# A change to a kernel

A Trainium2 kernel in raw Bass. Each change is traced through the code before it is run; then its result is given, and at the end why.

## The inputs

From the reference program:

~~~python
kernel_name = 'mk_adaln_d1_jaxref_r8_2db6c0'
_drawn_inputs = setup_inputs
def setup_inputs(seed: int=0):
    np.random.seed(seed)
    _w = jnp.asarray
    def _L0_attn_setup():
        import jax, jax.numpy as jnp
        import numpy as np
        BH = 32
        BW = 32
        key = jax.random.key(seed)
        k1, k2, k3, k4 = jax.random.split(key, 4)
        B, S, K, N = (2, 256, 512, 512)
        data = jax.random.normal(k1, (B, S, K), dtype=jnp.float32)
        weight = jax.random.normal(k2, (N, K), dtype=jnp.float32) * 0.02
        bias = jax.random.normal(k3, (N,), dtype=jnp.float32) * 0.02
        Nb, Kb = (N // BH, K // BW)
        block_on = jax.random.uniform(k4, (Nb, Kb)) < 0.3
        mask = jnp.repeat(jnp.repeat(block_on, BH, axis=0), BW, axis=1).astype(jnp.int32)
        return {'data': data, 'mask': mask, 'weight': weight, 'bias': bias}
    _L0_attn_in = _L0_attn_setup()
    def _L0_ffn_setup():
        import jax, jax.numpy as jnp
        import numpy as np
        DIM = 512
        HID = 1376
        R = 16
        SCALING = 32.0 / 16.0
        def _lora_linear(x, w, a, b):
            base = jnp.einsum('bsd,od->bso', x, w)
            low = jnp.einsum('bsr,or->bso', jnp.einsum('bsd,rd->bsr', x, a), b)
            return base + low * SCALING
        key = jax.random.key(seed)
        ks = jax.random.split(key, 10)
        s_in = 1.0 / np.sqrt(DIM)
        s_hid = 1.0 / np.sqrt(HID)
        return {'x': jax.random.normal(ks[0], (4, 256, DIM), jnp.float32), 'w1': jax.random.normal(ks[1], (HID, DIM), jnp.float32) * s_in, 'w3': jax.random.normal(ks[2], (HID, DIM), jnp.float32) * s_in, 'w2': jax.random.normal(ks[3], (DIM, HID), jnp.float32) * s_hid, 'lora_A1': jax.random.normal(ks[4], (R, DIM), jnp.float32) * s_in, 'lora_B1': jax.random.normal(ks[5], (HID, R), jnp.float32) * 0.02, 'lora_A3': jax.random.normal(ks[6], (R, DIM), jnp.float32) * s_in, 'lora_B3': jax.random.normal(ks[7], (HID, R), jnp.float32) * 0.02, 'lora_A2': jax.random.normal(ks[8], (R, HID), jnp.float32) * s_hid, 'lora_B2': jax.random.normal(ks[9], (DIM, R), jnp.float32) * 0.02}
    _L0_ffn_in = _L0_ffn_setup()
    _L0_c = _w((lambda *s: np.random.randn(*s).astype(np.float32) * 0.05)(2, 512))
    _L0_wmod = _w((lambda *s: np.random.randn(*s).astype(np.float32) * 0.05)(512, 6 * 512) * 512 ** (-0.5))
    _d = {'L0_attn_data': _L0_attn_in['data'], 'L0_attn_mask': _L0_attn_in['mask'], 'L0_attn_weight': _L0_attn_in['weight'], 'L0_attn_bias': _L0_attn_in['bias'], 'L0_ffn_w1': _L0_ffn_in['w1'], 'L0_ffn_w3': _L0_ffn_in['w3'], 'L0_ffn_w2': _L0_ffn_in['w2'], 'L0_ffn_lora_A1': _L0_ffn_in['lora_A1'], 'L0_ffn_lora_B1': _L0_ffn_in['lora_B1'], 'L0_ffn_lora_A3': _L0_ffn_in['lora_A3'], 'L0_ffn_lora_B3': _L0_ffn_in['lora_B3'], 'L0_ffn_lora_A2': _L0_ffn_in['lora_A2'], 'L0_ffn_lora_B2': _L0_ffn_in['lora_B2'], 'L0_c': _L0_c, 'L0_wmod': _L0_wmod}
    _x0 = _d['L0_attn_data']
    _d['L0_attn_data'] = jax.random.normal(jax.random.fold_in(jax.random.key(seed), 1), (2, 512, 512), dtype=_x0.dtype)
    del _x0
    return _d
def setup_inputs(seed=0):
    import zlib
    import numpy as np
    out = dict(_drawn_inputs(seed))
    spreads = {}
    factors = {'L0_attn_bias': 8.0}
    for name, (base, spread) in spreads.items():
        noise = np.random.default_rng([zlib.crc32(name.encode()), seed]).standard_normal(out[name].shape)
        drawn = base * np.exp(spread * noise) if base else spread * noise
        out[name] = jnp.asarray(drawn.astype(out[name].dtype))
    for name, factor in factors.items():
        out[name] = (out[name] * factor).astype(out[name].dtype)
    return out
~~~

## The kernel

This version passes the check below. Parts that the changes do not touch are left out, as marked.

~~~python
from contextlib import ExitStack
import numpy as np
import concourse.bass as bass
from concourse import mybir
P = 128
ALU = mybir.AluOpType
ACT = mybir.ActivationFunctionType
AX = mybir.AxisListType
F32 = mybir.dt.float32
F32R = mybir.dt.float32r
I32 = mybir.dt.int32
B, S, D, HID, R = 2, 512, 512, 1376, 16
BLOCK = 32
# ... lines 14 to 16 left out
KT = D // P
T = S // P
TILES = B * T
NORMS = 2 * TILES
HT = -(-HID // P)
WIDTH = [min(P, HID - j * P) for j in range(HT)]
NB = D // BLOCK
HALF = D // 2
SLOTS = 4
WARM_MATMULS = 12
RANKS = 4 * R
QUAD = 32
# ... lines 29 to 33 left out
LORA_COLS = LORA_A2 + A2_COLS
# ... lines 35 to 38 left out
def lora_start(n):
    return sum(hi - lo for i, (lo, hi) in enumerate(LORA_CUTS[0:n]) if (i in LORA_LATE) == (n in LORA_LATE))
# ... lines 41 to 49 stand in the diff
WHOLE_DVE = (0, 1)
X2_POOL = (0, 1, 2, T, T + 2)
# ... lines 52 to 63 left out
def side_jobs():
# ... lines 65 to 69 left out
        if s in STEP_TURN:
            jobs.append(("turn", STEP_TURN[s]))
# ... lines 72 to 78 stand in the diff
    with ExitStack() as ctx:
        def sb(name, shape, dt=F32, at=ctx):
            return at.enter_context(nc.sbuf_tensor(name, shape, dt))
        def sem(name):
            return ctx.enter_context(nc.semaphore(name))
        xt = sb("xt", [P, B, T, D])
        ht_hi = [sb(f"ht_hi{b}", [P, KT, S], F32R) for b in range(B)]
# ... lines 86 to 112 left out
        with ExitStack() as early:
            wa_hi, wa_lo = [None] * B, [None] * B
            for b in (1, 0):
                wa_hi[b] = sb(f"wa_hi{b}", [P, KT, D], F32R, early)
# ... lines 117 to 135 stand in the diff
            lora_raw = sb("lora_raw", [P, LORA_RAW], at=early)
            ident = sb("ident", [P, P], at=early)
# ... lines 138 to 143 stand in the diff
        up_a = ctx.enter_context(nc.psum_tensor("up_a", [P, S], F32))
        up_b = ctx.enter_context(nc.psum_tensor("up_b", [P, S], F32))
# ... lines 146 to 152 stand in the diff
        x_loaded = [[sem(f"x_loaded{b}_{t}") for t in range(T)] for b in range(B)]
# ... lines 154 to 160 stand in the diff
        wmod_gf_loaded = sem("wmod_gf_loaded")
# ... lines 162 to 164 left out
        silu_c_cleared = sem("silu_c_cleared")
        silu_c_ready = sem("silu_c_ready")
        bias_cleared = sem("bias_cleared")
# ... lines 168 to 176 left out
        wa_high_ready = [sem(f"wa_high_ready{b}") for b in range(B)]
# ... lines 178 to 183 stand in the diff
        ca_ready = sem("ca_ready")
# ... lines 185 to 191 left out
        uv_high_ready = sem("uv_high_ready")
        uv_ready = sem("uv_ready")
# ... lines 194 to 199 stand in the diff
        mod_rows_ready = sem("mod_rows_ready")
# ... lines 201 to 224 left out
        attn_out = sem("attn_out")
# ... lines 226 to 242 left out
        x2_by_dve = sem("x2_by_dve")
# ... lines 244 to 249 stand in the diff
            return uv_cols[:, k, 2 * b:2 * b + 1]
        def weight_parts(r):
            j, n = PIECES[r]
            if n < 2:
                half = slice(n * KT // 2, (n + 1) * KT // 2)
                src = raw[:, r % SLOTS, 0:KT * WIDTH[j]].rearrange("p (k m n) -> p k m n", k=KT // 2, m=2)
# ... lines 256 to 276 left out
        def moments_bank(b):
            return side[0] if b else up_b
        def load_gates(queue, n, b):
            dst = gate_row if n else gate_row_a[b]
            for q in range(KT):
                row = q * QUAD + b
# ... lines 283 to 287 left out
        def _(sp):
            def load_x(b):
                for t in range(T):
                    sp.dma_start(xt[:, b, t], x_rows[b, :, t]).then_inc(x_loaded[b][t], 16)
            def load_x_chunk(b, k):
                sp.dma_start(x_chunk(b, k), x_cols[b, :, k]).then_inc(xc_loaded[b][k], 16)
# ... lines 294 to 309 stand in the diff
            load_x_chunk(1, 0)
            sp.dma_start(sa_sb[:], wmod_sa).then_inc(sa_loaded, 16)
# ... lines 312 to 318 left out
            for r in range(3 * HT):
# ... lines 320 to 329 left out
                else:
                    sp.wait_ge(x_low_ready[1], r + 1)
                sp.dma_start(raw[:, r % SLOTS], ffn[r]).then_inc(raw_loaded[r % SLOTS], 16)
            for b in range(B):
                sp.wait_ge(*((down_gated, T) if b else (gates_ready, 2)))
                load_gates(sp, 1, b)
            for n in range(TILES):
                sp.wait_ge(*x2_done(n))
                sp.dma_start(out_rows[n // T, :, n % T], xt[:, n // T, n % T]).then_inc(stored, 16)
            sp.wait_ge(stored, 16 * TILES)
        @block.gpsimd
        def _(pool):
            nc.gpsimd.memset(silu_c[:], 0.0).then_inc(silu_c_cleared, 1)
            nc.gpsimd.memset(bias_sb[:], 0.0).then_inc(bias_cleared, 1)
            nc.gpsimd.memset(uv_cols[:], 0.0).then_inc(uv_cols_cleared, 1)
            nc.gpsimd.memset(f32(norm_cols[:]), 0.0).then_inc(norm_cols_cleared, 1)
            for n, power in enumerate((-0.5, 0.5)):
# ... lines 347 to 364 left out
            def x_low(k):
                pool.wait_ge(x_high_ready[1], k + 1)
                nc.gpsimd.tensor_tensor(ht_lo[1][:, k], x_chunk(1, k), f32(ht_hi[1][:, k]), ALU.subtract
                                        ).then_inc(x_low_ready[1], 1)
# ... lines 369 to 421 left out
                    add_x2(n)
# ... lines 423 to 446 stand in the diff
                act.wait_ge(gates_ready, 1)
                nc.scalar.activation(mod_rows[:], up_b[:, 0:HALF], ACT.Copy).then_inc(mod_rows_ready, 1)
            def x_high(b, k):
                act.wait_ge(xc_loaded[b][k], 16)
# ... lines 451 to 457 stand in the diff
                i = NORM_A[1]
                for t in range(T):
# ... lines 460 to 462 left out
                    nc.scalar.activation(hbuf[:, t % 2], xt[:, 1, t], ACT.Copy, accum_out=total[:, t:t + 1]
                                         ).then_inc(summed, 1)
                act.wait_ge(summed, T)
                nc.scalar.activation(total[:], total[:], ACT.Copy, scale=-1.0 / D).then_inc(summed, 1)
                act.wait_ge(summed, T + 1)
                nc.scalar.activation(moments[:, i, :, 0], total[:], ACT.Copy, scale=-1.0).then_inc(moments_ready[i], 1)
                for t in range(T):
                    if t >= 2:
                        act.wait_ge(moments_ready[i], t)
                    nc.scalar.activation(hbuf[:, t % 2], xt[:, 1, t], ACT.Square, bias=total[:, t:t + 1],
# ... lines 473 to 483 stand in the diff
                nc.scalar.activation(mod_rows[:, 0:P], gate_bank(n)[:, 0:P], ACT.Abs, scale=2.0
                                     ).then_inc(gate_abs_ready, 1)
            def high(q):
                act.wait_ge(turned, q + 1)
                act.wait_ge(cols_ready, 1)
                act.wait_ge(attn_out, T)
# ... lines 490 to 496 left out
            def modulate_tile(t):
                act.wait_ge(turned, KT + t + 1)
                act.wait_ge(cols_ready, 1)
                src = side[SIDE[("turn", t)] % 2]
                for k in range(KT):
                    last = nc.scalar.activation(
                        work[:, t, k * P:(k + 1) * P], src[:, k * P:(k + 1) * P], ACT.Identity,
                        bias=shift[:, k, 1:2], scale=one_plus[:, k, 1:2])
# ... lines 505 to 513 left out
            def weight_high(r):
                act.wait_ge(merged, r + 1)
                src, dst, _ = weight_parts(r)
                nc.scalar.activation(dst, src, ACT.Copy).then_inc(w_high_ready, 1)
            def lora_high(n):
                lo, hi = LORA_CUTS[n]
# ... lines 520 to 537 stand in the diff
            x_high(1, 1)
            x_high(1, 2)
            x_high(1, 3)
            gate_abs(0)
            lora_high(0)
            norm_rows_evacuate(0)
# ... lines 544 to 546 left out
            nc.scalar.activation(gate_row_a[0], up_b[:], ACT.Copy).then_inc(gate_copied, 1)
# ... lines 548 to 557 stand in the diff
            for q in range(KT):
                if q not in WHOLE_DVE:
                    whole(q)
            for s in range(B * HT):
# ... lines 562 to 565 left out
                nc.scalar.activation(g[0:w], up_a[0:w], ACT.Silu).then_inc(silu_ready, 1)
# ... lines 567 to 580 left out
                    modulate_tile(STEP_TURN[s])
# ... lines 582 to 587 stand in the diff
                nc.vector.bn_stats(stats[:, i, n % 2], src).then_inc(stats_ready[i], 1)
# ... lines 589 to 593 left out
            def norm(b, n, t):
                i = NORM_F[b]
                dve.wait_ge(rstd_ready[i], n + 1)
                nc.vector.tensor_scalar(work[:, t], xt[:, b, t], moments[:, i, n, 0:1], rstd[:, i, n:n + 1],
                                        ALU.subtract, ALU.mult).then_inc(normed, 1)
            def centres():
                dve.wait_ge(rstd_ready[NORM_F[0]], 2)
                nc.vector.scalar_tensor_tensor(centre[:], moments[:, NORM_F[0], 0:2, 0], -1.0, rstd[:, NORM_F[0], 0:2],
                                               ALU.mult, ALU.mult).then_inc(centre_ready, 2)
# ... lines 603 to 609 stand in the diff
                nc.vector.tensor_tensor(cols[:, :, :, 2], moments[:, NORM_A[b]], f32(cols[:, :, :, 0]), ALU.subtract
                                        ).then_inc(norm_cols_ready, 1)
            def low(q):
                dve.wait_ge(high_ready, q + 1)
                dve.wait_ge(*h_done(q))
                nc.vector.tensor_tensor(ht_lo[0][:, q], hbuf[:, q % 2], f32(ht_hi[0][:, q]), ALU.subtract
                                        ).then_inc(low_by_dve, 1)
            def whole(q):
                dve.wait_ge(high_ready, q + 1)
# ... lines 619 to 634 stand in the diff
                nc.vector.tensor_copy(shifts, up_b[:, P:2 * P].rearrange("p (k r) -> p k r", k=KT)[:, :, 0:B]
                                      ).then_inc(sa_ready, 1)
            def columns_f():
                dve.wait_ge(cols_out, 1)
                src = up_b[:, 0:HALF].rearrange("p (c v h b) -> p v h c b", c=2, v=2, h=2)
                nc.vector.tensor_copy(shift[:].rearrange("p (h c) b -> p h c b", h=2), src[:, 0, :, :, 0:B])
                nc.vector.tensor_scalar(one_plus[:].rearrange("p (h c) b -> p h c b", h=2), src[:, 1, :, :, 0:B],
                                        1.0, None, ALU.add).then_inc(cols_ready, 1)
            def mask_sum(k):
                dve.wait_ge(mask_loaded[k], 16)
                nc.vector.tensor_reduce(mask_part[:, k * NB:(k + 1) * NB],
                                        mask_sb[:, k].rearrange("p (n c) -> p n c", c=BLOCK),
                                        AX.X, ALU.add).then_inc(mask_summed, 1)
            def mask_weight(k):
                blocks = slice(k * NB, (k + 1) * NB)
                dve.wait_ge(mask_out, k + 1)
                nc.vector.tensor_scalar(block_on[:, blocks], up_a[:, blocks], 0.0, None, ALU.is_gt
                                        ).then_inc(block_on_ready, 1)
                dve.wait_ge(block_on_ready, k + 1)
                dve.wait_ge(wa_loaded[k], 16)
                tile = wa[:, k].rearrange("p (n c) -> p n c", c=BLOCK)
                nc.vector.tensor_tensor(tile, tile, block_on[:, blocks].unsqueeze(2).broadcast_to([P, NB, BLOCK]),
                                        ALU.mult).then_inc(wa_masked, 1)
            def masked_weight_low(b, k):
                dve.wait_ge(wa_high_ready[b], k + 1)
                nc.vector.scalar_tensor_tensor(wa_lo[b][:, k], wa[:, k], scale_col(b, k), f32(wa_hi[b][:, k]),
                                               ALU.mult, ALU.subtract).then_inc(wa_low_ready[b], 1)
            def uv_sum():
                dve.wait_ge(uv_out, 1)
                dve.wait_ge(bias_loaded, 16 * B)
                nc.vector.tensor_tensor(uv_rows[:], up_a[:], bias_sb[:], ALU.add).then_inc(uv_rows_ready, 1)
# ... lines 666 to 673 stand in the diff
                nc.vector.tensor_scalar(dst[:], gate_bank(n)[:, 0:P], 0.0, -0.5, ALU.is_ge, ALU.add
                                        ).then_inc(gate_sign_ready, 1)
                dve.wait_ge(gate_sign_ready, n + 1)
                nc.vector.scalar_tensor_tensor(dst[:], mod_rows[:, 0:P], 2 * GATE_MIN, dst[:], ALU.max, ALU.mult
# ... lines 678 to 685 left out
            def attn_gate(b, i):
                t = ORDER[i]
                dve.wait_ge(attn_out, b * T + i + 1)
                dve.wait_ge(rstd_ready[NORM_A[b]], T)
                if b:
                    dve.wait_ge(gate_row_loaded[0][b], 16 * KT)
                    dve.wait_ge(*x1_done(i))
                else:
                    dve.wait_ge(gate_copied, 1)
                nc.vector.scalar_tensor_tensor(mid[b * T + t], attn[b][t][:], rstd[:, NORM_A[b], t:t + 1], gate_row_a[b],
                                               ALU.mult, ALU.mult).then_inc(attn_gated, 1)
# ... lines 697 to 710 left out
            def weight_low(r):
                src, high, low_part = weight_parts(r)
                dve.wait_ge(w_high_ready, r + 1)
                nc.vector.tensor_tensor(low_part, src, f32(high), ALU.subtract).then_inc(w_ready, 1)
            def down_end(n):
# ... lines 716 to 720 left out
                nc.vector.tensor_tensor(work[:, t], acc[t][:], gate_row[:], ALU.mult).then_inc(down_gated, 1)
                if n in X2_POOL:
                    return
                dve.wait_ge(down_gated, n + 1)
# ... lines 725 to 746 stand in the diff
            masked_weight_low(1, 1)
            norm_parts(0)
            columns_sa()
            masked_weight_low(1, 2)
# ... lines 751 to 771 left out
            norm(0, 2, ORDER[2])
# ... lines 773 to 784 stand in the diff
                if s == 5:
# ... lines 786 to 826 left out
        def _(pe):
# ... lines 828 to 840 left out
            def turn(q):
# ... lines 842 to 845 left out
                elif q == 2:
                    pe.wait_ge(norm_rows_ready, 2)
                dst = turn_bank(q)
                for t in range(T):
                    last = nc.tensor.transpose(dst[:, t * P:(t + 1) * P], work[:, t, q * P:(q + 1) * P], ident[:])
                last.then_inc(turned, 1)
            def turn_tile(t):
                dst = free_side(("turn", t))
                pe.wait_ge(normed, 2 + t + 1)
# ... lines 855 to 875 stand in the diff
                                                sa_sb[:, k, q * P:(q + 1) * P], start=(k == 0), stop=(k == KT - 1))
# ... lines 877 to 882 stand in the diff
                pe.wait_ge(block_on_ready, KT)
                pe.wait_ge(wa_masked, KT)
                for k in range(KT):
                    last = nc.tensor.matmul(up_a[k * QUAD:(k + 1) * QUAD], uv_cols[:, k], wa[:, k],
                                            start=True, stop=True)
                last.then_inc(uv_out, 1)
# ... lines 889 to 903 stand in the diff
                pe.wait_ge(gate_copied, 1)
                for k in range(KT):
                    for q in range(4):
                        at = ((SHIFT_F, SCALE_F)[q // 2] - GATE_A) * D + q % 2 * HALF
                        last = nc.tensor.matmul(up_b[q * QUAD:(q + 1) * QUAD, 0:HALF], silu_c[:, k],
                                                wmod_sb[:, k, at:at + HALF], start=(k == 0), stop=(k == KT - 1))
                last.then_inc(mod_out, 1)
            def columns_f():
                pe.wait_ge(mod_rows_ready, 1)
                for c in range(2):
                    last = nc.tensor.transpose(up_b[:, c * P:(c + 1) * P], mod_rows[:, c * P:(c + 1) * P], ident[:])
                last.then_inc(cols_out, 1)
            def gate_rows(n):
                at = ((GATE_F if n else GATE_A) - GATE_A) * D
                dst = free_side(("gate", 1)) if n else up_b
# ... lines 919 to 923 left out
                for k in range(KT):
                    for q in range(KT):
                        last = nc.tensor.matmul(dst[q * QUAD:(q + 1) * QUAD, 0:P], silu_c[:, k],
# ... lines 927 to 929 left out
            def spread_gate():
                pe.wait_ge(gates_ready, 1)
                pe.wait_ge(norm_rows_ready, 1)
                for q in range(KT):
                    last = nc.tensor.matmul(up_b[:, q * P:(q + 1) * P],
                                            const[:, SELECT + q:SELECT + q + 1].broadcast_to([P, P]),
                                            gates_a[:], start=True, stop=True)
                last.then_inc(gate_spread, 1)
            def mask_blocks(k):
                blocks = slice(k * NB, (k + 1) * NB)
                pe.wait_ge(mask_summed, k + 1)
                if k:
                    pe.wait_ge(block_on_ready, k)
                nc.tensor.matmul(up_a[:, blocks], block_ones[:], mask_part[:, blocks],
# ... lines 944 to 950 stand in the diff
                else:
                    pe.wait_ge(x_low_ready[b], k + 1)
                h, w = ((ht_hi, wa_hi), (ht_hi, wa_lo), (ht_lo, wa_hi))[m]
                for t in tiles:
                    if b and k == 0 and m == 0 and t in ORDER[0:2]:
                        pe.wait_ge(attn_gated, ORDER.index(t) + 1)
                    nc.tensor.matmul(attn[b][t][:], h[b][:, k, t * P:(t + 1) * P], w[b][:, k],
                                     start=(k == 0 and m == 0), stop=False)
# ... lines 959 to 966 stand in the diff
                j, n = PIECES[r]
# ... lines 968 to 970 left out
                elif r == 1:
                    pe.wait_ge(uv_ready, 1)
                else:
                    free_side(("merge", r))
                dst = merge_bank(r)
                if n < 2:
                    pe.wait_ge(b13_ready, 2 * (j + 1))
                    for k in range(KT // 2):
                        at = LORA_A13 + (n * KT // 2 + k) * P
                        last = nc.tensor.matmul(dst[:, k * 2 * w:(k + 1) * 2 * w], parts[:, at:at + P],
                                                b13[:, :, 0:w], start=True, stop=True)
                else:
                    pe.wait_ge(parts_ready, 4 if j < 2 else len(LORA_CUTS))
                    at, b2 = LORA_A2 + (j // 2) * P, LORA_B2 + j % 2 * D
                    last = nc.tensor.matmul(dst[0:w], parts[:, at:at + w], parts[:, b2:b2 + D], start=True, stop=True)
# ... lines 986 to 1010 left out
            def down(s, t):
# ... lines 1012 to 1020 left out
                last = nc.tensor.matmul(acc[t][:], lo, down_hi[j][0:w], start=False, stop=(j == HT - 1))
                if j == HT - 1:
                    last.then_inc(down_out, 1)
            def warm(count):
                for _ in range(count):
                    nc.tensor.matmul(acc[3][:], g_hi[0][:, 0:P], g_hi[0][:], start=True, stop=True)
# ... lines 1027 to 1056 stand in the diff
            attend(1, 1, 0, first)
            attend(1, 1, 1, first)
            uv()
            attend(1, 0, 2, first)
# ... lines 1061 to 1075 left out
            for m in range(3):
                attend(1, 1, m, last_two)
            columns_f()
            for m in range(3):
# ... lines 1080 to 1089 stand in the diff
            for s in range(B * HT):
                if s == HT:
# ... lines 1092 to 1125 left out
def launch_inputs(x, mask, weight, bias, w1, w3, w2, a1, b1, a3, b3, a2, b2, c, wmod):
    def by_feature(m):
        return m.reshape(KT, P, -1).transpose(1, 0, 2)
    ffn = np.zeros((3 * HT, P, D), np.float32)
    for j, w in enumerate(WIDTH):
        both = np.stack([by_feature(up[j * P:j * P + w].T) for up in (w1, w3)], axis=2)
# ... lines 1132 to 1134 left out
    def stack(rows):
        return np.tile(rows, (RANKS // R, 1))
    lora = np.zeros((P, LORA_COLS), np.float32)
    for n, (a, b) in enumerate(((a1, b1), (a3, b3))):
        rows = slice(n * RANKS, (n + 1) * RANKS)
# ... lines 1140 to 1143 left out
        at = LORA_A2 + (j // 2) * P
        lora[(j % 2) * RANKS:(j % 2 + 1) * RANKS, at:at + w] = stack(a2[:, j * P:j * P + w])
    p = np.arange(P)
    consts = np.zeros((P, CONST_COLS), np.float32)
    consts[:, KEEP_B] = -(p // (2 * R) % 2)
    consts[:, KEEP_A] = -(p // R % 2)
    for n in range(2):
# ... lines 1151 to 1162 stand in the diff
        "mask": by_feature(mask.T),
        "weight": by_feature(weight.T),
# ... lines 1165 to 1176 stand in the diff
           L0_ffn_lora_A1, L0_ffn_lora_B1, L0_ffn_lora_A3, L0_ffn_lora_B3, L0_ffn_lora_A2, L0_ffn_lora_B2,
# ... lines 1178 to 1190 left out
    build(nc, out=out, **args)
    return run_bass_kernel_spmd(nc, [arrays], core_ids=[0]).results[0]["out"]
~~~

## The check

Each version is built for the chip and then run in the instruction-level simulator with its race detector on. The run must end, and the outputs must be finite and agree with the reference within bounds. A version can fail by a data race, a semaphore race, a deadlock, NaN or inf, wrong values, a read of memory that it has not written, or a refusal by the build. The simulator fills memory that was never written with NaN and refuses most reads of bytes that still belong to an earlier tile. The race detector takes semaphore waits and drains, with what follows from them, as order. Queue order serves between TensorE's matmuls and transposes, except in the row-tile case below; on another engine it does not order a compute instruction's write after an earlier compute instruction's read, whatever the distance. It also counts as data races, when nothing orders them, two engines on one PSUM bank and 32-partition quadrant, reads included; two matmuls from different row tiles of one tiling mode into one bank and quadrant; and two Pool instructions in which different Q7 cores both read or both write the same 16 partitions, the cores being counted from each operand's start partition. A wait on an engine's compute instruction covers its earlier compute instructions. Most reads of SBUF or PSUM bytes last written under another tensor's name are refused, padding included.

## Change 1, to the kernel above

~~~diff
--- before.py
+++ after.py
@@ -41,9 +41,11 @@
 LORA_RAW = lora_start(3) + 2 * D
 ROWS = 6
 SELECT, UV_SELECT = 0, KT
-KEEP_B = UV_SELECT + 2 * QUAD
+KEEP_B = UV_SELECT + P
 KEEP_A, KEEP_UV, HALF_ON = KEEP_B + 1, KEEP_B + 2, KEEP_B + 3
 CONST_COLS = HALF_ON + 2
+ALL_ROWS = B * ROWS
+TILE_ROWS = (T - 1) * QUAD + ALL_ROWS
 ORDER = (2, 3, 0, 1)
 NORM_A, NORM_F = (0, 2), (1, 3)
 X1_POOL = (0, 1)
@@ -72,7 +74,7 @@
     return jobs
 SIDE_JOBS = side_jobs()
 SIDE = {job: n for n, job in enumerate(SIDE_JOBS)}
-def build(nc, x, x_cols, mask, weight, bias, ffn, lora, c, wmod_ca, wmod_sa, wmod, identity, blocks, consts, out):
+def build(nc, x, x_cols, mask, weight, bias, ffn, lora, c, wmod_ca, wmod_sa, wmod, identity, consts, out):
     x_rows = x.rearrange("(b p t) d -> b p t d", b=B, p=P)
     out_rows = out.rearrange("b (p t) d -> b p t d", p=P)
     wmod_rows = wmod.rearrange("(k p) n -> p k n", p=P)
@@ -117,19 +119,18 @@
                 wa_lo[b] = sb(f"wa_lo{b}", [P, KT, D], F32R, early)
             ca_sb = sb("ca_sb", [P, KT, KT, P], at=early)
             sa_sb = sb("sa_sb", [P, KT, D], at=early)
-            uv_parts = sb("uv_parts", [2 * QUAD, D], F32R, early)
-            norm_rows = sb("norm_rows", [2 * QUAD, S], F32R, early)
+            uv_parts = sb("uv_parts", [P, D], F32R, early)
+            norm_rows = sb("norm_rows", [P, S], F32R, early)
             wmod_sb = sb("wmod_sb", [P, KT, 4 * D], at=early)
             wa = sb("wa", [P, KT, D], at=early)
             mask_sb = sb("mask_sb", [P, KT, D], I32, at=early)
             mask_part = sb("mask_part", [P, KT * NB], at=early)
             block_on = sb("block_on", [P, KT * NB], at=early)
-            ct = sb("ct", [P, KT, B], at=early)
+            ct = sb("ct", [P, KT + 1, B], at=early)
             silu_c = sb("silu_c", [P, KT, QUAD], at=early)
             uv_cols = sb("uv_cols", [P, KT, QUAD], at=early)
-            norm_cols = sb("norm_cols", [P, T, QUAD + ROWS], F32R, early)
+            norm_cols = sb("norm_cols", [P, T * (P + QUAD)], F32R, early)
             mod_rows = sb("mod_rows", [P, HALF], at=early)
-            gates_a = sb("gates_a", [P, P], at=early)
             block_ones = sb("block_ones", [P, P], at=early)
             hbuf = sb("hbuf", [P, 2, S], at=early)
             const = sb("const", [P, CONST_COLS], at=early)
@@ -138,6 +139,7 @@
         weight_tiles(range(1, HT), ctx)
         bias_sb = gate_row
         uv_rows = g
+        gates_a = block_ones
         mid = [wa[:, t] for t in range(T)] * B
         gate_row_a = [mask_sb[:, b].bitcast(F32) for b in range(B)]
         acc = [ctx.enter_context(nc.psum_tensor(f"acc{t}", [P, D], F32)) for t in range(T)]
@@ -146,7 +148,8 @@
         side = [ctx.enter_context(nc.psum_tensor(f"side{n}", [P, 512], F32)) for n in range(2)]
         attn = [[side[0], side[1], acc[0], acc[1]], [acc[2], acc[3], acc[0], acc[1]]]
         c_loaded = sem("c_loaded")
-        blocks_loaded = sem("blocks_loaded")
+        blocks_cleared = sem("blocks_cleared")
+        blocks_ready = sem("blocks_ready")
         const_loaded = sem("const_loaded")
         ident_loaded = sem("ident_loaded")
         bias_loaded = sem("bias_loaded")
@@ -154,7 +157,7 @@
         xc_loaded = [[sem(f"xc_loaded{b}_{k}") for k in range(KT)] for b in range(B)]
         mask_loaded = [sem(f"mask_loaded{k}") for k in range(KT)]
         wa_loaded = [sem(f"wa_loaded{k}") for k in range(KT)]
-        ca_loaded = [sem(f"ca_loaded{n}") for n in range(2)]
+        ca_loaded = [sem(f"ca_loaded{k}") for k in range(KT)]
         sa_loaded = sem("sa_loaded")
         wmod_ga_loaded = sem("wmod_ga_loaded")
         wmod_f_loaded = sem("wmod_f_loaded")
@@ -178,6 +181,7 @@
         wa_low_ready = [sem(f"wa_low_ready{b}") for b in range(B)]
         x_high_ready = [sem(f"x_high_ready{b}") for b in range(B)]
         x_low_ready = [sem(f"x_low_ready{b}") for b in range(B)]
+        x_first_ready = sem("x_first_ready")
         ca_out = sem("ca_out")
         ca_rows_ready = sem("ca_rows_ready")
         ca_cols_out = sem("ca_cols_out")
@@ -194,6 +198,7 @@
         deviation_ready = sem("deviation_ready")
         norm_high_ready = sem("norm_high_ready")
         norm_cols_ready = sem("norm_cols_ready")
+        norm_first_cleared = sem("norm_first_cleared")
         norm_rows_out = sem("norm_rows_out")
         norm_rows_ready = sem("norm_rows_ready")
         mod_out = sem("mod_out")
@@ -244,6 +249,13 @@
         stored = sem("stored")
         def f32(ap):
             return ap.bitcast(F32)
+        def x_high_done(b, k):
+            if b == 0:
+                return (x_high_ready[0], k) if k else (x_first_ready, 1)
+            return x_high_ready[1], k + 1
+        def norm_values(b):
+            tiles = norm_cols[:].rearrange("p (t c) -> p t c", t=T)
+            return tiles[:, :, b * ROWS:(b + 1) * ROWS]
         def x_chunk(b, k):
             return (work, raw)[b][:, k]
         def scale_col(b, k):
@@ -294,16 +306,14 @@
             def load_lora(n):
                 lo, hi = LORA_CUTS[n]
                 if n in LORA_LATE:
-                    sp.wait_ge(ca_out, 2)
+                    sp.wait_ge(ca_out, KT)
                 sp.dma_start(lora_place(n), lora[:, lo:hi]).then_inc(lora_loaded[n], 16)
             def load_mod(lo, hi, loaded):
                 sp.dma_start(wmod_sb[:, :, (lo - GATE_A) * D:(hi - GATE_A) * D], wmod_rows[:, :, lo * D:hi * D]
                              ).then_inc(loaded, 16)
             for k in range(KT):
                 sp.dma_start(mask_sb[:, k], mask[:, k]).then_inc(mask_loaded[k], 16)
-                if k < 2:
-                    at = slice(1, KT) if k else slice(0, 1)
-                    sp.dma_start(ca_sb[:, at], wmod_ca[:, at]).then_inc(ca_loaded[k], 16)
+                sp.dma_start(ca_sb[:, k], wmod_ca[:, k]).then_inc(ca_loaded[k], 16)
                 sp.dma_start(wa[:, k], weight[:, k]).then_inc(wa_loaded[k], 16)
                 load_x_chunk(0, k)
             load_x(0)
@@ -423,24 +433,21 @@
         @block.scalar
         def _(act):
             act.dma_start(ct[:], c).then_inc(c_loaded, 16)
-            act.dma_start(block_ones[:], blocks).then_inc(blocks_loaded, 16)
+            act.wait_ge(c_loaded, 16)
+            act.wait_ge(silu_c_cleared, 1)
+            nc.scalar.activation(silu_c[:, :, 0:B], ct[:, 0:KT], ACT.Silu).then_inc(silu_c_ready, 1)
             act.dma_start(ident[:], identity).then_inc(ident_loaded, 16)
-            act.dma_start(const[:], consts).then_inc(const_loaded, 16)
             act.wait_ge(bias_cleared, 1)
             for b in range(B):
                 act.dma_start(bias_sb[2 * b + 1:2 * b + 2], bias).then_inc(bias_loaded, 16)
-            act.wait_ge(c_loaded, 16)
-            act.wait_ge(silu_c_cleared, 1)
-            nc.scalar.activation(silu_c[:, :, 0:B], ct[:], ACT.Silu).then_inc(silu_c_ready, 1)
-            def ca_evacuate(n):
-                act.wait_ge(ca_out, n + 1)
-                if n:
-                    act.wait_ge(ca_cols_out, 1)
-                rows = P if n else QUAD
-                nc.scalar.activation(mod_rows[0:rows, 0:P], up_b[0:rows, 0:P], ACT.Copy).then_inc(ca_rows_ready, 1)
+            def ca_evacuate(k):
+                act.wait_ge(ca_out, k + 1)
+                if k:
+                    act.wait_ge(ca_cols_out, k)
+                nc.scalar.activation(mod_rows[:, 0:P], up_b[:, 0:P], ACT.Copy).then_inc(ca_rows_ready, 1)
             def sa_evacuate():
                 act.wait_ge(sa_out, 1)
-                act.wait_ge(ca_cols_out, 2)
+                act.wait_ge(ca_cols_out, KT)
                 nc.scalar.activation(mod_rows[:, 0:P], up_b[:, 0:P], ACT.Copy).then_inc(sa_rows_ready, 1)
             def mod_evacuate():
                 act.wait_ge(mod_out, 1)
@@ -451,7 +458,7 @@
                 nc.scalar.activation(ht_hi[b][:, k], x_chunk(b, k), ACT.Copy).then_inc(x_high_ready[b], 1)
             def masked_weight_high(b, k):
                 act.wait_ge(wa_masked, k + 1)
-                act.wait_ge(ca_ready, 2 if k else 1)
+                act.wait_ge(ca_ready, k + 1)
                 nc.scalar.activation(wa_hi[b][:, k], wa[:, k], ACT.Identity, scale=scale_col(b, k)
                                      ).then_inc(wa_high_ready[b], 1)
             def sums():
@@ -473,11 +480,13 @@
                                          accum_out=moments[:, i, t, 1:2]).then_inc(moments_ready[i], 1)
             def norm_rows_evacuate(b):
                 act.wait_ge(norm_rows_out, b + 1)
-                at = slice(b * QUAD, b * QUAD + ROWS)
-                nc.scalar.activation(norm_rows[at], moments_bank(b)[at], ACT.Copy).then_inc(norm_rows_ready, 1)
+                if b:
+                    act.wait_ge(attn_out, T)
+                nc.scalar.activation(norm_rows[0:TILE_ROWS], moments_bank(b)[0:TILE_ROWS], ACT.Copy
+                                     ).then_inc(norm_rows_ready, 1)
             def uv_high():
                 act.wait_ge(uv_selected, 1)
-                nc.scalar.activation(uv_parts[:], up_a[0:2 * QUAD], ACT.Copy).then_inc(uv_high_ready, 1)
+                nc.scalar.activation(uv_parts[:], up_a[:], ACT.Copy).then_inc(uv_high_ready, 1)
             def gate_abs(n):
                 act.wait_ge(gate_out, n + 1)
                 act.wait_ge(*((cols_out, 1) if n else (sa_cols_out, 1)))
@@ -520,18 +529,13 @@
                 act.wait_ge(lora_loaded[n], 16)
                 nc.scalar.activation(parts[:, lo:hi], lora_place(n), ACT.Copy).then_inc(parts_high_ready, 1)
             ca_evacuate(0)
-            x_high(0, 0)
+            act.dma_start(const[:], consts).then_inc(const_loaded, 16)
             masked_weight_high(0, 0)
-            ca_evacuate(1)
-            x_high(0, 1)
-            masked_weight_high(0, 1)
-            masked_weight_high(1, 0)
-            x_high(0, 2)
-            masked_weight_high(0, 2)
-            masked_weight_high(1, 1)
-            x_high(0, 3)
-            masked_weight_high(0, 3)
-            masked_weight_high(1, 2)
+            for k in range(1, KT):
+                ca_evacuate(k)
+                x_high(0, k)
+                masked_weight_high(0, k)
+                masked_weight_high(1, k - 1)
             masked_weight_high(1, 3)
             x_high(1, 0)
             sa_evacuate()
@@ -548,10 +552,10 @@
             sums()
             mod_evacuate()
             weight_high(0)
+            norm_rows_evacuate(1)
             norm(0)
             norm(1)
             weight_high(1)
-            norm_rows_evacuate(1)
             lora_high(2)
             for q in range(KT):
                 high(q)
@@ -582,6 +586,11 @@
         @block.vector
         def _(dve):
             nc.vector.memset(f32(g_hi[0][:]), 1.0).then_inc(warm_ready, 1)
+            nc.vector.memset(block_ones[:], 0.0).then_inc(blocks_cleared, 1)
+            dve.wait_ge(blocks_cleared, 1)
+            for n in range(P // BLOCK):
+                at = slice(n * BLOCK, (n + 1) * BLOCK)
+                nc.vector.memset(block_ones[at, at], 1.0).then_inc(blocks_ready, 1)
             def moment(i, n, src):
                 if n >= 2:
                     dve.wait_ge(moments_ready[i], n - 1)
@@ -603,7 +612,10 @@
             def norm_parts(b):
                 dve.wait_ge(deviation_ready, b + 1)
                 dve.wait_ge(norm_cols_cleared, 1)
-                cols = norm_cols[:, :, b * QUAD:b * QUAD + ROWS].rearrange("p t (v c) -> p t v c", v=2)
+                if b:
+                    dve.wait_ge(norm_rows_out, 1)
+                    nc.vector.memset(f32(norm_values(0)), 0.0).then_inc(norm_first_cleared, 1)
+                cols = norm_values(b).rearrange("p t (v c) -> p t v c", v=2)
                 nc.vector.tensor_copy(cols[:, :, :, 0:2], moments[:, NORM_A[b]].unsqueeze(3).broadcast_to([P, T, 2, 2])
                                       ).then_inc(norm_high_ready, 1)
                 dve.wait_ge(norm_high_ready, b + 1)
@@ -619,16 +631,17 @@
                 nc.vector.tensor_scalar(hbuf[:, q % 2], turn_bank(q)[:], one_plus[:, q, 0:1], shift[:, q, 0:1],
                                         ALU.mult, ALU.add).then_inc(h_by_dve, 1)
             def x_low(k):
-                dve.wait_ge(x_high_ready[0], k + 1)
+                dve.wait_ge(*x_high_done(0, k))
                 nc.vector.tensor_tensor(ht_lo[0][:, k], x_chunk(0, k), f32(ht_hi[0][:, k]), ALU.subtract
                                         ).then_inc(x_low_ready[0], 1)
-            def columns_ca(n):
+            def x_first():
+                dve.wait_ge(xc_loaded[0][0], 16)
+                nc.vector.tensor_copy(ht_hi[0][:, 0], x_chunk(0, 0)).then_inc(x_first_ready, 1)
+            def columns_ca(k):
                 dve.wait_ge(uv_cols_cleared, 1)
-                dve.wait_ge(ca_cols_out, n + 1)
-                src = up_b[:, 2 * P:3 * P].rearrange("p (k r) -> p k r", k=KT)[:, 1:KT, 0:B] if n else up_b[:, P:P + B]
-                scales = uv_cols[:, :, 0:2 * B].rearrange("p k (b v) -> p k b v", v=2)[:, :, :, 0]
-                nc.vector.tensor_scalar(scales[:, 1:KT] if n else scales[:, 0], src, 1.0, None, ALU.add
-                                        ).then_inc(ca_ready, 1)
+                dve.wait_ge(ca_cols_out, k + 1)
+                scales = uv_cols[:, k, 0:2 * B].rearrange("p (b v) -> p b v", v=2)[:, :, 0]
+                nc.vector.tensor_scalar(scales, acc[2][:, k * B:(k + 1) * B], 1.0, None, ALU.add).then_inc(ca_ready, 1)
             def columns_sa():
                 dve.wait_ge(sa_cols_out, 1)
                 shifts = uv_cols[:, :, 0:2 * B].rearrange("p k (b v) -> p k b v", v=2)[:, :, :, 1]
@@ -666,8 +679,8 @@
             def uv_split():
                 dve.wait_ge(uv_high_ready, 1)
                 dve.wait_ge(const_loaded, 16)
-                nc.vector.scalar_tensor_tensor(uv_parts[:], f32(uv_parts[:]), const[0:2 * QUAD, KEEP_UV:KEEP_UV + 1],
-                                               up_a[0:2 * QUAD], ALU.mult, ALU.add).then_inc(uv_ready, 1)
+                nc.vector.scalar_tensor_tensor(uv_parts[:], f32(uv_parts[:]), const[:, KEEP_UV:KEEP_UV + 1],
+                                               up_a[:], ALU.mult, ALU.add).then_inc(uv_ready, 1)
             def gates_of(n):
                 dst = (gates_a, gates_f)[n]
                 dve.wait_ge(gate_abs_ready, n + 1)
@@ -725,22 +738,18 @@
                 nc.vector.tensor_tensor(xt[:, b, t], work[:, t], xt[:, b, t], ALU.add).then_inc(x2_by_dve, 1)
             mask_sum(0)
             mask_weight(0)
+            columns_ca(0)
+            x_first()
+            x_low(0)
             mask_sum(1)
-            columns_ca(0)
-            x_low(0)
             masked_weight_low(0, 0)
-            mask_weight(1)
-            mask_sum(2)
-            columns_ca(1)
-            x_low(1)
-            masked_weight_low(0, 1)
-            mask_weight(2)
-            mask_sum(3)
-            x_low(2)
-            masked_weight_low(0, 2)
-            mask_weight(3)
-            x_low(3)
-            masked_weight_low(0, 3)
+            for k in range(1, KT):
+                mask_weight(k)
+                columns_ca(k)
+                x_low(k)
+                if k + 1 < KT:
+                    mask_sum(k + 1)
+                masked_weight_low(0, k)
             masked_weight_low(1, 0)
             for t in range(T):
                 moment_a(0, t)
@@ -773,12 +782,13 @@
             norm(0, 3, ORDER[3])
             weight_low(0)
             weight_low(1)
-            for i in range(T):
-                attn_gate(1, i)
+            attn_gate(1, 0)
             for q in range(KT):
                 if q in WHOLE_DVE:
                     whole(q)
                 low(q)
+            for i in range(1, T):
+                attn_gate(1, i)
             lora_part(2)
             for s in range(B * HT):
                 w = WIDTH[s % HT]
@@ -855,21 +865,23 @@
                 for k in range(KT):
                     last = nc.tensor.transpose(dst[:, k * P:(k + 1) * P], work[:, t, k * P:(k + 1) * P], ident[:])
                 last.then_inc(turned, 1)
-            def rows_ca(n):
-                pe.wait_ge(ca_loaded[n], 16)
-                for k in range(KT):
-                    for q in range(1, KT) if n else (0,):
-                        last = nc.tensor.matmul(up_b[q * QUAD:(q + 1) * QUAD, 0:P], silu_c[:, k], ca_sb[:, q, k],
-                                                start=(k == 0), stop=(k == KT - 1))
+            def rows_ca(k):
+                pe.wait_ge(ca_loaded[k], 16)
+                if k:
+                    pe.wait_ge(ca_rows_ready, k)
+                for i in range(KT):
+                    last = nc.tensor.matmul(up_b[i * QUAD:(i + 1) * QUAD, 0:P], silu_c[:, i], ca_sb[:, k, i],
+                                            start=True, stop=True)
                 last.then_inc(ca_out, 1)
-            def columns_ca(n):
-                pe.wait_ge(ca_rows_ready, n + 1)
-                rows = P if n else QUAD
-                nc.tensor.transpose(up_b[:, (n + 1) * P:(n + 1) * P + rows], mod_rows[0:rows, 0:P],
-                                    ident[0:rows, 0:rows]).then_inc(ca_cols_out, 1)
+            def columns_ca(k):
+                pe.wait_ge(ca_rows_ready, k + 1)
+                if k:
+                    pe.wait_ge(ca_ready, k)
+                nc.tensor.matmul(acc[2][:, k * B:(k + 1) * B], mod_rows[:, 0:P], ct[:, KT], start=True, stop=True
+                                 ).then_inc(ca_cols_out, 1)
             def rows_sa():
                 pe.wait_ge(sa_loaded, 16)
-                pe.wait_ge(ca_ready, 2)
+                pe.wait_ge(ca_rows_ready, KT)
                 for k in range(KT):
                     for q in range(KT):
                         last = nc.tensor.matmul(up_b[q * QUAD:(q + 1) * QUAD, 0:P], silu_c[:, k],
@@ -877,6 +889,7 @@
                 last.then_inc(sa_out, 1)
             def columns_sa():
                 pe.wait_ge(sa_rows_ready, 1)
+                pe.wait_ge(ident_loaded, 16)
                 nc.tensor.transpose(up_b[:, P:2 * P], mod_rows[:, 0:P], ident[:]).then_inc(sa_cols_out, 1)
             def uv():
                 pe.wait_ge(sa_ready, 1)
@@ -889,15 +902,15 @@
             def uv_select():
                 pe.wait_ge(uv_rows_ready, 1)
                 pe.wait_ge(const_loaded, 16)
-                nc.tensor.matmul(up_a[0:2 * QUAD], const[:, UV_SELECT:UV_SELECT + 2 * QUAD], uv_rows[:],
+                nc.tensor.matmul(up_a[:], const[:, UV_SELECT:UV_SELECT + P], uv_rows[:],
                                  start=True, stop=True).then_inc(uv_selected, 1)
             def turn_moments(b):
                 pe.wait_ge(norm_cols_ready, b + 1)
                 pe.wait_ge(*((attn_gated, T) if b else (gates_ready, 1)))
                 dst = moments_bank(b)
                 for t in range(T):
-                    last = nc.tensor.transpose(dst[0:b * QUAD + ROWS, t * P:(t + 1) * P],
-                                               f32(norm_cols[:, t, 0:b * QUAD + ROWS]), ident[:])
+                    last = nc.tensor.transpose(dst[0:TILE_ROWS, t * P:(t + 1) * P],
+                                               f32(norm_cols[:, t * P:t * P + TILE_ROWS]), ident[:])
                 last.then_inc(norm_rows_out, 1)
             def mod_rows_f():
                 pe.wait_ge(wmod_f_loaded, 16)
@@ -944,7 +957,7 @@
                                  start=True, stop=True).then_inc(mask_out, 1)
             def attend(b, k, m, tiles):
                 if m == 0:
-                    pe.wait_ge(x_high_ready[b], k + 1)
+                    pe.wait_ge(*x_high_done(b, k))
                     pe.wait_ge(wa_high_ready[b], k + 1)
                 elif m == 1:
                     pe.wait_ge(wa_low_ready[b], k + 1)
@@ -959,8 +972,8 @@
             def attend_end(b):
                 pe.wait_ge(norm_rows_ready, b + 1)
                 pe.wait_ge(uv_ready, 1)
-                rows = slice(b * QUAD, b * QUAD + ROWS)
                 for t in ORDER:
+                    rows = slice(t * QUAD, t * QUAD + ALL_ROWS)
                     nc.tensor.matmul(attn[b][t][:], norm_rows[rows, t * P:(t + 1) * P], uv_parts[rows],
                                      start=False, stop=True).then_inc(attn_out, 1)
             def merge(r):
@@ -1027,30 +1040,22 @@
             every, first, last_two = range(T), range(2), range(2, T)
             pe.wait_ge(warm_ready, 1)
             warm(WARM_MATMULS)
+            pe.wait_ge(blocks_ready, P // BLOCK)
+            mask_blocks(0)
             pe.wait_ge(silu_c_ready, 1)
             rows_ca(0)
-            pe.wait_ge(blocks_loaded, 16)
-            mask_blocks(0)
-            pe.wait_ge(ident_loaded, 16)
             columns_ca(0)
-            mask_blocks(1)
-            attend(0, 0, 0, every)
-            rows_ca(1)
-            attend(0, 0, 2, every)
-            columns_ca(1)
-            attend(0, 0, 1, every)
-            mask_blocks(2)
-            attend(0, 1, 0, every)
-            attend(0, 1, 2, every)
-            attend(0, 1, 1, every)
-            mask_blocks(3)
-            attend(0, 2, 0, every)
-            attend(0, 2, 2, every)
-            attend(0, 2, 1, every)
-            attend(0, 3, 0, every)
-            attend(0, 3, 2, every)
-            rows_sa()
-            attend(0, 3, 1, every)
+            for k in range(KT):
+                attend(0, k, 0, every)
+                if k + 1 < KT:
+                    mask_blocks(k + 1)
+                    rows_ca(k + 1)
+                attend(0, k, 2, every)
+                if k + 1 < KT:
+                    columns_ca(k + 1)
+                else:
+                    rows_sa()
+                attend(0, k, 1, every)
             attend(1, 0, 0, first)
             attend(1, 0, 1, first)
             columns_sa()
@@ -1080,10 +1085,11 @@
                 attend(1, 2, m, last_two)
             pe.wait_ge(parts_ready, 2)
             merge(0)
-            for m in range(3):
-                attend(1, 3, m, last_two)
+            attend(1, 3, 0, last_two)
+            attend(1, 3, 1, last_two)
+            turn_moments(1)
+            attend(1, 3, 2, last_two)
             merge(1)
-            turn_moments(1)
             attend_end(1)
             for q in range(KT):
                 turn(q)
@@ -1151,12 +1157,16 @@
         consts[:, HALF_ON + n] = p // RANKS == n
     for q in range(KT):
         consts[q * QUAD, SELECT + q] = 1.0
-    for b in range(B):
-        rows = slice(b * QUAD, b * QUAD + ROWS)
-        consts[rows, KEEP_UV] = -(np.arange(ROWS) % 3 == 1).astype(np.float32)
-        for q in range(KT):
-            for r in range(ROWS):
-                consts[q * QUAD + 2 * b + r // 3, UV_SELECT + b * QUAD + r] = 1.0 if r // 3 else -1.0
+    for t in range(T):
+        for r in range(ALL_ROWS):
+            b, row = r // ROWS, t * QUAD + r
+            consts[row, KEEP_UV] = -float(r % 3 == 1)
+            for q in range(KT):
+                consts[q * QUAD + 2 * b + r % ROWS // 3, UV_SELECT + row] = 1.0 if r % ROWS // 3 else -1.0
+    select = np.zeros((P, 1, B), np.float32)
+    for q in range(KT):
+        for b in range(B):
+            select[q * QUAD + b, 0, b] = 1.0
     return {
         "x": x.reshape(B * S, D),
         "x_cols": x.reshape(B, P, T, KT, P).transpose(0, 4, 3, 2, 1).reshape(B, P, KT, S),
@@ -1165,12 +1175,11 @@
         "bias": bias.reshape(1, D),
         "ffn": ffn,
         "lora": lora,
-        "c": by_feature(c.T),
+        "c": np.concatenate([by_feature(c.T), select], axis=1),
         "wmod_ca": wmod[:, SCALE_A * D:GATE_A * D].reshape(KT, P, KT, P).transpose(1, 2, 0, 3),
         "wmod_sa": by_feature(wmod[:, SHIFT_A * D:SCALE_A * D]),
         "wmod": wmod,
         "identity": np.eye(P, dtype=np.float32),
-        "blocks": (p[:, None] // BLOCK == p // BLOCK).astype(np.float32),
         "consts": consts,
     }
 def kernel(L0_attn_data, L0_attn_mask, L0_attn_weight, L0_attn_bias, L0_ffn_w1, L0_ffn_w3, L0_ffn_w2,
~~~

### Trace

1. The hunks, in order.
- Constants: `KEEP_B = UV_SELECT + P` (132); `ALL_ROWS` = 12; `TILE_ROWS` = 3·32+12 = 108.
- `build` loses `blocks`.
- Buffers: `uv_parts` and `norm_rows` get 128 rows; `ct` gets a fifth slice; `norm_cols` becomes [P, 640]; `gates_a` becomes another Python name for `block_ones`.
- Semaphores: `blocks_cleared`, `blocks_ready`, four `ca_loaded`, `x_first_ready`, `norm_first_cleared`.
- Helpers `x_high_done` and `norm_values`.
- SP: four `ca_sb` loads; late lora loads wait for `ca_out` 4.
- ACT: silu first, `const` load later, four `ca_evacuate`, 108-row `norm_rows_evacuate`, the second one moved before `norm(0)`.
- DVE: memsets of `block_ones`, `x_first`, per-k `columns_ca`, a memset in `norm_parts(1)`, `attn_gate(1, 1..3)` after `low`.
- PE: per-k `rows_ca`/`columns_ca` (into `acc[2]`), `attend_end` on row tile t, `turn_moments(1)` earlier.
- Host: `consts`, `select`, `c`.

2. Who writes `block_ones` before the first read? DVE clears it, waits `blocks_cleared` 1, then sets four 32×32 blocks at partitions 0, 32, 64, 96, each adding 1. PE waits `blocks_ready` 4, then `mask_blocks(0)`. The alias shares one tensor handle, so no other tensor's name is involved. `gates_of(0)` overwrites it after `gate_abs_ready`, which follows `gate_out`, which PE signals after its mask matmuls. That chain orders both the write after read and the write after write.

3. Does the scale arithmetic hold? `wmod_ca` is [p, out, in, n], so `ca_sb[:, k, i]` is output chunk k and contraction chunk i. `rows_ca(k)` puts the partial of chunk i in rows 32i+b; M = 32 fills all 128 rows, with zeros from the cleared part of `silu_c`. `start=True` is right because each quadrant receives one term. `columns_ca` computes `mod_rows.T @ ct[:, KT]`, and `select[q * QUAD + b, 0, b] = 1.0` sums the four partials per batch. The result is [P, 2] at `acc[2][:, 2k:2k+2]`; DVE adds 1 into `uv_cols[:, k, 0]` and `[.., 2]`, which `scale_col(b, k)` reads. PE's read of `ct` follows `silu_c_ready`, which ACT signals after its wait on `c_loaded`. The values agree.

4. Banks in that path. `rows_ca(1)` overwrites `up_b` after `ca_rows_ready` 1; `ca_evacuate(1)` overwrites `mod_rows` after `ca_cols_out` 1; `columns_ca(1)` writes `acc[2]` after `ca_ready` 1, so DVE's read of the first pair is over. For k = 3 the values are 3, 3, 3. `rows_sa` waits `ca_rows_ready` 4; nothing in the new path has DVE read `up_b`, so the removed `ca_ready` wait there is not missed. Could `attend(1, 0, 0, first)` hit `acc[2]` (tile 0 of batch 1) while DVE still reads it? PE has already passed `attend(0, 3, 0)`, which needed `wa_high_ready[0]` 4, and ACT gave that only after `ca_ready` 4. No conflict remains there.

5. Deadlock walk of the early loop. PE: `mask_blocks(0)`, `rows_ca(0)`, `columns_ca(0)`. DVE: `mask_weight(0)` on `mask_out` 1, `columns_ca(0)`, `x_first`, `x_low(0)`, `mask_sum(1)`, then `masked_weight_low(0, 0)`. ACT: `ca_evacuate(0)`, `masked_weight_high(0, 0)`, `ca_evacuate(1)`. PE at k = 0: `attend(0, 0, 0)`, then `mask_blocks(1)` on `mask_summed` 2, `rows_ca(1)`, `attend(0,0,2)`, `columns_ca(1)` on `ca_rows_ready` 2, which ACT gives from `ca_out` 2 and `ca_cols_out` 1. At k = 2 the same with 3 and 4: `mask_sum(3)` follows `x_low(2)`, which needs ACT's `x_high(0, 2)`; ACT reaches that after `ca_evacuate(2)` and the k = 1 weights. At k = 3 only `rows_sa` is left. SP's first loop has no wait, and the late lora wait on `ca_out` 4 depends only on data from that loop.

6. `x_high_ready[0]` now reaches only 3. `x_high_done(0, k)` asks k for k = 1..3, which matches. A stale wait for 4 would hang, but every printed waiter was changed; the left-out lines cannot be judged. `x_first` uses `tensor_copy` into F32R, the form `norm_parts` already uses for its high part, so the split stays exact.

7. `norm_cols` geometry. Tile t's values stand at 160t+6b. The window `t * P` to `t * P + 108` gives row 32t+6b: 0, 32, 64, 96. For t = 3 the window is 384..492 and the values end at 492; no window takes another tile's values, and the rest is zero from the Pool memset. `attend_end` takes rows 32t..32t+11 of both operands. Starts of 0/32/64/96 are the row tiles that the Trainium skill allows. The four row tiles write four different banks, and tile t keeps one row tile for both batches, so shared `acc[0]` and `acc[1]` always see row tile 2 and 3.

8. Do the other batch's rows contribute? At b = 0 rows 6..11 are zero, because `norm_parts(1)` waits `norm_rows_out` 1. At b = 1 DVE has cleared `norm_values(0)` after that wait, and PE's `norm_cols_ready` 2 covers the memset. Host `UV_SELECT` and `KEEP_UV` repeat the old signs with r % 6. `norm_rows_evacuate(1)` overwrites after `attn_out` 4, so `attend_end(0)` has finished reading.

9. Does that new DVE wait hang? Batch 1's moments come from ACT's `sums()`, which follows `norm_rows_evacuate(0)`, itself waiting for `norm_rows_out` 1. So the order was already implied.

10. The moved ACT evacuation needs PE's `turn_moments(1)`: `norm_cols_ready` 2 and `attn_gated` 4. `weight_high(0)` before it needs `merge(0)`, which PE issues earlier. DVE's `weight_low(1)` now depends on this evacuation, so `norm_parts(1)` and `attn_gate(0, ·)` have to precede it; the printed DVE tail from `norm(0, 2, ...)` contains neither, so they stand earlier. `side[0]` is free by `attn_gated` 4, and `turn(2)` still waits `norm_rows_ready` 2.

11. `attn_gate(1, 1..3)` now follows `whole`/`low`. Those need `turned`, and PE issues `turn(q)` right after `attend_end(1)`. Batch 1's results are in `acc[0..3]`; the shown turn wait concerns `side[0]`. Lines 842 to 845 are left out, and a wait there on a later `attn_gated` would be the only cycle.

12. Remaining. `columns_sa` gains the `ident_loaded` wait ahead of every transpose. `uv_select`, `uv_high` and `uv_split` all cover 128 rows. `const` still has its waits in `uv_select` and `uv_split`. Growth is about 1.7 KiB per partition (+1952 +256 +8 −512); the total cannot be formed.

13. Weighing: no race, cycle or wrong value follows from the printed lines. The riskiest new access is the reuse of `acc[2]` for the scale columns, closed by `act.wait_ge(ca_ready, k + 1)` ahead of `wa_high_ready`. What remains is space and hidden waits on `x_high_ready[0]` or in `turn`. The forecast is a pass.

Verdict before the run: it passes the check (chance of passing: 80 in 100).

### Result

The version passed the check.

## Why change 1 passed

A near version failed with a data race:

~~~text
RaceCondition: Serialization hazard (Pool instruction with Q7 core 0 writing SBUF partitions 32-47 then Pool instruction with Q7 core 2 writing SBUF partitions 32-47): the earlier instruction is Pool instruction #8 and engine Pool is only synchronized with Pool instructions through #6 when the current instruction issues; two Q7 cores both reading, or both writing, the same 16 SBUF partitions at the same time can corrupt data and hang the Pool engine (seen on trn2 hardware). Make the Pool engine wait for the earlier instruction's completion before it issues the current one.
Earlier instruction:
[cut]
~~~

From that version to this one:

~~~diff
--- before.py
+++ after.py
@@ -351,9 +351,4 @@
         def _(pool):
             nc.gpsimd.memset(silu_c[:], 0.0).then_inc(silu_c_cleared, 1)
-            nc.gpsimd.memset(block_ones[:], 0.0).then_inc(blocks_cleared, 1)
-            pool.wait_ge(blocks_cleared, 1)
-            for n in range(P // BLOCK):
-                at = slice(n * BLOCK, (n + 1) * BLOCK)
-                nc.gpsimd.memset(block_ones[at, at], 1.0).then_inc(blocks_ready, 1)
             nc.gpsimd.memset(bias_sb[:], 0.0).then_inc(bias_cleared, 1)
             nc.gpsimd.memset(uv_cols[:], 0.0).then_inc(uv_cols_cleared, 1)
@@ -592,4 +587,9 @@
         def _(dve):
             nc.vector.memset(f32(g_hi[0][:]), 1.0).then_inc(warm_ready, 1)
+            nc.vector.memset(block_ones[:], 0.0).then_inc(blocks_cleared, 1)
+            dve.wait_ge(blocks_cleared, 1)
+            for n in range(P // BLOCK):
+                at = slice(n * BLOCK, (n + 1) * BLOCK)
+                nc.vector.memset(block_ones[at, at], 1.0).then_inc(blocks_ready, 1)
             def moment(i, n, src):
                 if n >= 2:
@@ -783,10 +783,11 @@
             weight_low(0)
             weight_low(1)
-            for i in range(T):
-                attn_gate(1, i)
+            attn_gate(1, 0)
             for q in range(KT):
                 if q in WHOLE_DVE:
                     whole(q)
                 low(q)
+            for i in range(1, T):
+                attn_gate(1, i)
             lora_part(2)
             for s in range(B * HT):
~~~

The fragile place is the build of `block_ones`, which used to arrive by DMA. This version does it on the Vector engine: a clear, `dve.wait_ge(blocks_cleared, 1)`, then four memsets of `block_ones[at, at]` starting at partitions 0, 32, 64 and 96. PE reads only after `pe.wait_ge(blocks_ready, P // BLOCK)`.

The near version issued the same five memsets from Pool. Pool cores count from the operand's start partition, so core 0 writes partitions 32-47 in the memset starting at 32, while core 2 writes them in a memset starting at 0. The message names just that: core 0, then core 2, both on 32-47, with Pool synchronised through #6 only and the earlier instruction #8. The pair is likely the n = 1 memset and `nc.gpsimd.memset(bias_sb[:], 0.0)`. No wait stood between them; `pool.wait_ge(blocks_cleared, 1)` covered Pool's instructions only up to the clear.

The deciding rule comes from the stated check and the message; the GPSIMD page adds that consecutive Pool instructions are no barrier between cores. With the memsets on the Vector engine, the printed opening Pool memsets all take whole tensors with no partition offset. The move of `attn_gate` in the other hunk does not touch this.

The trace in hindsight. No step decided it alone. Step 2 traced `block_ones` to DVE and PE's wait, which closes the access, but did not ask which engine may safely write at starts 32, 64 and 96; the near version's fault lies there. Step 5 says the late lora wait "depends only on data from that loop"; false: `rows_ca(0)` also follows `pe.wait_ge(silu_c_ready, 1)` and `pe.wait_ge(blocks_ready, P // BLOCK)`, fed by ACT's `ct` load and the memsets. It is harmless, as neither waits on SP. Recounted: 132, 108, 640, 384..492 and +1704 bytes hold. Steps 6, 9, 10 and 11 rested in part on left-out lines; the pass settles the doubts on `x_high_ready[0]` and on `turn`, for the simulator only, and the doubt on space.

To carry over. When a change has an on-chip engine build a constant in partition blocks, check on Pool that no two instructions from different start partitions, neighbouring or not, have different Q7 cores both read or both write the same 16 partitions without a wait or an explicit drain between them.
